# A change to a kernel

A Trainium2 kernel in raw Bass. Each change is traced through the code before it is run; then its result is given, and at the end why.

## The inputs

From the reference program:

~~~python
kernel_name = 'mk_prb_d1_jaxref_r2_6b548a'
_drawn_inputs = setup_inputs
def setup_inputs(seed: int=0):
    np.random.seed(seed)
    _w = jnp.asarray
    def _L0_attn_setup():
        import jax, jax.numpy as jnp
        import numpy as np
        N, B, C = (144, 64, 512)
        H = 16
        P_PER_TASK = 4
        NUM_TASKS = 7
        def _prompt_mask(n, p, num_tasks, dtype):
            P = (num_tasks + 1) * p
            r = jnp.arange(n)[:, None]
            c = jnp.arange(n)[None, :]
            blocked = (c < P) & ~((r < P) & (r >= c // p * p))
            return jnp.where(blocked, -jnp.inf, 0.0).astype(dtype)
        key = jax.random.key(seed)
        k1, k2, k3 = jax.random.split(key, 3)
        x = jax.random.normal(k1, (N, B, C), dtype=jnp.float32)
        Wqkv = jax.random.normal(k2, (3 * C, C), dtype=jnp.float32) * 0.02
        bqkv = jnp.zeros((3 * C,), dtype=jnp.float32)
        Wproj = jax.random.normal(k3, (C, C), dtype=jnp.float32) * 0.02
        bproj = jnp.zeros((C,), dtype=jnp.float32)
        return {'x': x, 'Wqkv': Wqkv, 'bqkv': bqkv, 'Wproj': Wproj, 'bproj': bproj}
    _L0_attn_in = _L0_attn_setup()
    def _L0_ffn_setup():
        import jax, jax.numpy as jnp
        import numpy as np
        FP8_MAX = 448.0
        SCALE = 1.0
        _FP8_DTYPE = getattr(jnp, 'float8_e4m3fn', jnp.float16)
        def quantize_e4m3(t, scale):
            return jnp.clip(t / scale, -FP8_MAX, FP8_MAX).astype(_FP8_DTYPE)
        key = jax.random.key(seed)
        kx, kw = jax.random.split(key)
        B, N, C, F = (8, 2048, 512, 512)
        x = jax.random.normal(kx, (B, N, C), dtype=jnp.float32)
        weight = jax.random.normal(kw, (F, C), dtype=jnp.float32) * 0.02
        bias = jnp.zeros((F,), dtype=jnp.float32)
        return {'x': x, 'weight': weight, 'bias': bias}
    _L0_ffn_in = _L0_ffn_setup()
    _d = {'L0_attn_x': _L0_attn_in['x'], 'L0_attn_Wqkv': _L0_attn_in['Wqkv'], 'L0_attn_bqkv': _L0_attn_in['bqkv'], 'L0_attn_Wproj': _L0_attn_in['Wproj'], 'L0_attn_bproj': _L0_attn_in['bproj'], 'L0_ffn_weight': _L0_ffn_in['weight'], 'L0_ffn_bias': _L0_ffn_in['bias']}
    _x0 = _d['L0_attn_x']
    _d['L0_attn_x'] = jax.random.normal(jax.random.fold_in(jax.random.key(seed), 1), (8, 2048, 512), dtype=_x0.dtype)
    del _x0
    return _d
def setup_inputs(seed=0):
    import zlib
    import numpy as np
    out = dict(_drawn_inputs(seed))
    spreads = {'L0_attn_bqkv': (0.0, 0.1), 'L0_attn_bproj': (0.0, 0.1), 'L0_ffn_bias': (0.0, 0.1)}
    factors = {}
    for name, (base, spread) in spreads.items():
        noise = np.random.default_rng([zlib.crc32(name.encode()), seed]).standard_normal(out[name].shape)
        drawn = base * np.exp(spread * noise) if base else spread * noise
        out[name] = jnp.asarray(drawn.astype(out[name].dtype))
    for name, factor in factors.items():
        out[name] = (out[name] * factor).astype(out[name].dtype)
    return out
~~~

## The kernel

This version passes the check below.

~~~python
from contextlib import ExitStack
import concourse.bass as bass
from concourse import mybir
F32 = mybir.dt.float32
F16 = mybir.dt.float16
BF16 = mybir.dt.bfloat16
FP8 = mybir.dt.float8e4
I32 = mybir.dt.int32
ALU = mybir.AluOpType
ACT = mybir.ActivationFunctionType
AX_X = mybir.AxisListType.X
AX_XY = mybir.AxisListType.XY
P = 128
N = 8
B = 2048
C = 512
H = 16
D = C // H
KC = C // P
QKV = 3 * C
EPS = 1e-5
PROMPT = 4
TILES = N * B // P
PAIR = 2 * N
QUAD = 4 * C
UNITS = 12
FP8_MAX = 448.0
CHIP_FP8_MAX = 240.0
L_STATS, L_CENTRE, L_NORM, L_KV, L_Q, L_FIRST, L_QK, L_SHIFT, L_SOFT, L_PV, L_SUM, L_RES, L_SPLIT, L_LIN, L_PROJ = \
    1, 2, 3, 4, 5, 7, 8, 9, 10, 11, 12, 12, 13, 14, 15
XT, OT, PRODS = 4, 2, 4
def units_before(n):
    g, r = n // N, n % N
    return UNITS * g + r + max(0, r - 4)
def keys_of(n):
    return PROMPT if n % N < PROMPT else N
def key_units(n):
    return [(units_before(n) + q, 4 * q) for q in range(1 if n % N < PROMPT else 2)]
def heavy_count(i, n):
    return i * N + (n // N) * 4 + max(0, n % N - 3)
def last_unit(n):
    return units_before(n + 1) - 1
def tile_count(i, n):
    return i * PAIR + (n + 1)
def ring_count(i, n, size):
    return i * (PAIR // size) + n // size + 1
def unit_count(i, u):
    return i * (2 * UNITS) + (u + 1)
def after(eng, sem, count):
    if not isinstance(count, int) or count > 0:
        eng.wait_ge(sem, count)
LATE_SUM, LATE_PV = TILES - 5, TILES - 2
def tile(i, n):
    return i * PAIR + n
def live(i, j, lag):
    return not isinstance(i, int) or 0 <= i * PAIR + j - lag < TILES
def at(i, j, first_slot):
    return isinstance(i, int) and (i, j) == (0, first_slot)
def run_slots(eng, slot):
    for j in range(PAIR):
        slot(0, j)
    for i in range(1, TILES // PAIR):
        for j in range(PAIR):
            slot(i, j)
    for j in range(PAIR):
        slot(TILES // PAIR, j)
def attention_and_fp8_linear(nc, x, Wqkv, bqkv, Wproj, bproj, Wffn, bffn, out):
    x_v = x.rearrange("n (i two b) c -> n i two b c", two=2, b=P)
    out_v = out.rearrange("n (i two b) c -> n i two b c", two=2, b=P)
    with ExitStack() as ctx:
        def sb(name, shape, dt):
            return ctx.enter_context(nc.sbuf_tensor(name, shape, dt))
        def bank(name):
            return ctx.enter_context(nc.psum_tensor(name, [P, 512], F32))
        def sem(name):
            return ctx.enter_context(nc.semaphore(name))
        wqkv_hi = sb("wqkv_hi", [P, KC, QKV], F16)
        wqkv_lo = sb("wqkv_lo", [P, KC, QKV], F16)
        wproj_hi = sb("wproj_hi", [P, KC, C], F16)
        wproj_lo = sb("wproj_lo", [P, KC, C], F16)
        wffn_q = sb("wffn_q", [P, KC, C], BF16)
        out_bias_rows = sb("out_bias_rows", [P, C], BF16)
        q_bias = sb("q_bias", [P, C], F32)
        k_bias = sb("k_bias", [P, C], F32)
        v_bias_col = sb("v_bias_col", [P, KC], F32)
        bqkv_nat = sb("bqkv_nat", [P, QKV // P], F32)
        ones = sb("ones", [P, P], BF16)
        ident = sb("ident", [P, P], F32)
        amax = sb("amax", [P, 8], F32)
        scale = sb("scale", [P, 2], F32)
        unscale = sb("unscale", [P, 2], F32)
        exponent = sb("exponent", [P, 2], I32)
        exp_scale = sb("exp_scale", [P, 1], F32)
        out_scale = sb("out_scale", [P, 1], F32)
        out_unscale = sb("out_unscale", [P, 1], F32)
        minus_half = sb("minus_half", [P, 1], F32)
        xn = sb("xn", [P, 4, C], F32)
        xs = sb("xs", [P, 4, C], F32)
        stats = sb("stats", [P, 6], F32)
        mean_var = sb("mean_var", [P, 2, 2], F32)
        minus_mean = sb("minus_mean", [P, 1], F32)
        var_eps = sb("var_eps", [P, 1], F32)
        rstd = sb("rstd", [P, 2, 1], F32)
        x16 = sb("x16", [P, 2, 2 * C], F16)
        x8 = sb("x8", [P, 2, C], FP8)
        xT = sb("xT", [P, XT, 2 * KC, P], F16)
        xT8 = sb("xT8", [P, PAIR, KC // 2, P], F16)
        kv = sb("kv", [P, 2 * 2 * N * C], F32)
        k_all = kv[:, 0:2 * N * C].rearrange("p (g m c) -> p g m c", g=2, m=N)
        v_all = kv[:, 2 * N * C:4 * N * C].rearrange("p (g c m) -> p g c m", g=2, m=N)
        linear16 = sb("linear16", [P, C], F16)
        prod_qk = sb("prod_qk", [P, 5, C], F32)
        q_first = sb("q_first", [P, C], F32)
        scores = sb("scores", [P, 2, H, N], F32)
        row_max = sb("row_max", [P, 2, H], F32)
        shifted = sb("shifted", [P, 2, H, N], F32)
        exps = sb("exps", [P, 4, H, N], F32)
        row_sum = sb("row_sum", [P, H], F32)
        inv_sum = sb("inv_sum", [P, 4, H], F32)
        probs = sb("probs", [P, 2, H, N], F32)
        prod_pv = sb("prod_pv", [P, PRODS, QUAD], F32)
        o_nat = sb("o_nat", [P, 2, C], F32)
        o16 = sb("o16", [P, 2, 2 * C], F16)
        oT = sb("oT", [P, OT, 2 * KC, P], F16)
        projected = sb("projected", [P, C], F32)
        k_ps, v_ps, lin_ps, proj_ps = (bank(n) for n in ("k_ps", "v_ps", "lin_ps", "proj_ps"))
        q_ps = tuple(bank(f"q_ps{k}") for k in range(4))
        wqkv_nat = kv[:, 0:6144].rearrange("p (j c) -> p j c", c=C)
        wproj_nat = kv[:, 6144:8192].rearrange("p (j c) -> p j c", c=C)
        wffn_nat = kv[:, 8192:10240]
        clipped = kv[:, 10240:12288]
        half_w = kv[:, 12288:14336]
        q_small = kv[:, 14336:14848].bitcast(FP8)
        q_half_small = kv[:, 14848:15360].bitcast(FP8)
        q_half = kv[:, 15360:15872].bitcast(FP8)
        diagonals = kv[:, 15872:16064].bitcast(BF16).rearrange("p (a n) -> p a n", n=P)
        bo_all, bffn_all = (prod_pv[:, 0, k * C:(k + 1) * C] for k in range(2))
        bias_rest = prod_pv[:, 1, 0:C]
        bias_parts = [prod_pv[:, 1, C + k * (C // 2):C + (k + 1) * (C // 2)].bitcast(BF16) for k in range(3)]
        wk_loaded = sem("wk_loaded")
        wv_loaded = sem("wv_loaded")
        wq_loaded = sem("wq_loaded")
        wproj_loaded = sem("wproj_loaded")
        wffn_loaded = sem("wffn_loaded")
        bqkv_loaded = sem("bqkv_loaded")
        bq_loaded = sem("bq_loaded")
        bk_loaded = sem("bk_loaded")
        v_bias_loaded = sem("v_bias_loaded")
        out_biases_loaded = sem("out_biases_loaded")
        consts_set = sem("consts_set")
        ident_ready = sem("ident_ready")
        amax_steps = sem("amax_steps")
        amax_parts = sem("amax_parts")
        amax_ready = sem("amax_ready")
        scale_steps = sem("scale_steps")
        scales_ready = sem("scales_ready")
        bias_steps = sem("bias_steps")
        bias_rows_ready = sem("bias_rows_ready")
        k_bias_ready = sem("k_bias_ready")
        q_bias_ready = sem("q_bias_ready")
        banks_opened = sem("banks_opened")
        o_split_seen, oT_free_seen, x_hi_q_seen, xT8_free_seen, x_lo_seen, xT_free_seen = (
            sem(n) for n in ("o_split_seen", "oT_free_seen", "x_hi_q_seen", "xT8_free_seen", "x_lo_seen", "xT_free_seen"))
        out_biases_scaled = sem("out_biases_scaled")
        out_bias_summed = sem("out_bias_summed")
        v_bias_split = sem("v_bias_split")
        v_bias_projected = sem("v_bias_projected")
        wffn_clipped = sem("wffn_clipped")
        wffn_halved = sem("wffn_halved")
        q_half_ready = sem("q_half_ready")
        small_ready = sem("small_ready")
        diagonals_ready = sem("diagonals_ready")
        wffn_transposed = sem("wffn_transposed")
        wffn_ready = sem("wffn_ready")
        w_transposed = sem("w_transposed")
        w_hi_ready = sem("w_hi_ready")
        w_ready = sem("w_ready")
        x_loaded = [sem(f"x_loaded{k}") for k in range(4)]
        res_loaded = [sem(f"res_loaded{k}") for k in range(4)]
        y_stored = [sem(f"y_stored{k}") for k in range(4)]
        xT_moved = [sem(f"xT_moved{k}") for k in range(XT)]
        xT8_moved = [sem(f"xT8_moved{k}") for k in range(2)]
        oT_moved = [sem(f"oT_moved{k}") for k in range(OT)]
        stats_ready = sem("stats_ready")
        mean_var_ready = sem("mean_var_ready")
        minus_mean_ready = sem("minus_mean_ready")
        centred_ready = sem("centred_ready")
        var_ready = sem("var_ready")
        rstd_ready = sem("rstd_ready")
        xn_ready = sem("xn_ready")
        x_hi_q_ready = sem("x_hi_q_ready")
        x_lo_ready = sem("x_lo_ready")
        k_preset, q_preset, proj_preset = (sem(n) for n in ("k_preset", "q_preset", "proj_preset"))
        q_summed, k_summed, v_summed, lin_summed = (
            sem(n) for n in ("q_summed", "k_summed", "v_summed", "lin_summed"))
        k_kept, v_kept, lin_rounded = (sem(n) for n in ("k_kept", "v_kept", "lin_rounded"))
        qk_multiplied = sem("qk_multiplied")
        q_copied = sem("q_copied")
        first_key_multiplied = sem("first_key_multiplied")
        qk_reduced = sem("qk_reduced")
        max_ready = sem("max_ready")
        shifted_ready = sem("shifted_ready")
        exps_ready = sem("exps_ready")
        sum_ready = sem("sum_ready")
        inv_ready = sem("inv_ready")
        probs_ready = sem("probs_ready")
        pv_multiplied = sem("pv_multiplied")
        pv_summed = sem("pv_summed")
        o_hi_ready = sem("o_hi_ready")
        o_lo_ready = sem("o_lo_ready")
        proj_summed = sem("proj_summed")
        proj_scaled = sem("proj_scaled")
        y_ready = sem("y_ready")
        late_pv_multiplied, late_o_lo_ready, late_y_ready = (
            sem(n) for n in ("late_pv_multiplied", "late_o_lo_ready", "late_y_ready"))
        def proj_bank(t):
            return q_ps[0] if t >= LATE_SUM and t % 2 else proj_ps
        banks = (lin_ps, proj_ps, k_ps, v_ps, *q_ps)
        N_PARTS = 4 * KC
        def part_bank(w):
            return banks[(KC + w) % len(banks)]
        def part_place(w):
            what, c = w // KC, w % KC
            if what == 3:
                return wproj_hi, wproj_lo, c, 0, 1
            return wqkv_hi, wqkv_lo, c, (C, 2 * C, 0)[what], 0
        block = ctx.enter_context(nc.Block())
        @block.sync
        def _(sp):
            sp.dma_start(wffn_nat.rearrange("p (j c) -> p j c", c=C),
                         Wffn.rearrange("(j p) c -> p j c", p=P)).then_inc(wffn_loaded, 16)
            Wqkv_v = Wqkv.rearrange("(j p) c -> p j c", p=P)
            sp.dma_start(wqkv_nat[:, KC:2 * KC], Wqkv_v[:, KC:2 * KC]).then_inc(wk_loaded, 16)
            sp.dma_start(wqkv_nat[:, 2 * KC:3 * KC], Wqkv_v[:, 2 * KC:3 * KC]).then_inc(wv_loaded, 16)
            sp.dma_start(wqkv_nat[:, 0:KC], Wqkv_v[:, 0:KC]).then_inc(wq_loaded, 16)
            sp.dma_start(wproj_nat, Wproj.rearrange("(j p) c -> p j c", p=P)).then_inc(wproj_loaded, 16)
            sp.dma_start(bqkv_nat[:, :], bqkv.rearrange("(p j) -> p j", p=P)).then_inc(bqkv_loaded, 16)
            sp.dma_start(k_bias[:, :], bqkv[C:2 * C].partition_broadcast(P)).then_inc(bk_loaded, 16)
            sp.dma_start(q_bias[:, :], bqkv[0:C].partition_broadcast(P)).then_inc(bq_loaded, 16)
            with nc.allow_non_contiguous_dma(reason="512 numbers, once"):
                sp.dma_start(v_bias_col[:, :], bqkv[2 * C:3 * C].rearrange("(k p) -> p k", p=P)).then_inc(v_bias_loaded, 16)
            sp.dma_start(bo_all, bproj.partition_broadcast(P)).then_inc(out_biases_loaded, 16)
            sp.dma_start(bffn_all, bffn.partition_broadcast(P)).then_inc(out_biases_loaded, 16)
            def slot(i, j):
                if live(i, j, 0):
                    n = j
                    after(sp, x_lo_ready, tile_count(i, n - 4))
                    sp.dma_start(xn[:, n % 4, :], x_v[n % N, i, n // N]).then_inc(x_loaded[n % 4], 16)
                if live(i, j, L_RES):
                    n = j - L_RES
                    after(sp, y_stored[n % 4], 16 * (ring_count(i, n, 4) - 1))
                    sp.dma_start(xs[:, n % 4, :],
                                 x_v[n % N, i + n // PAIR, (n // N) % 2]).then_inc(res_loaded[n % 4], 16)
                if at(i, j, L_SPLIT):
                    sp.wait_ge(v_bias_projected, 1)
                if live(i, j, L_SPLIT):
                    n = j - L_SPLIT
                    if tile(i, n) >= LATE_PV:
                        sp.wait_ge(late_o_lo_ready, tile(i, n) - LATE_PV + 1)
                    else:
                        after(sp, o_lo_ready, tile_count(i, n))
                    sp.sem_inc(o_split_seen, 1)
                    after(sp, proj_summed, tile_count(i, n - OT))
                    sp.sem_inc(oT_free_seen, 1)
                    sp.dma_start_transpose(oT[:, n % OT, :, :], o16[:, n % 2, :]).then_inc(oT_moved[n % OT], 16)
                if live(i, j, L_NORM):
                    n = j - L_NORM
                    after(sp, x_hi_q_ready, tile_count(i, n))
                    sp.sem_inc(x_hi_q_seen, 1)
                    after(sp, lin_summed, tile_count(i, n - 12))
                    sp.sem_inc(xT8_free_seen, 1)
                    sp.dma_start_transpose(xT8[:, n % PAIR, :, :],
                                           x8[:, n % 2, :].bitcast(F16)).then_inc(xT8_moved[n % 2], 16)
                    after(sp, x_lo_ready, tile_count(i, n))
                    sp.sem_inc(x_lo_seen, 1)
                    after(sp, q_summed, tile_count(i, n - XT))
                    sp.sem_inc(xT_free_seen, 1)
                    sp.dma_start_transpose(xT[:, n % XT, :, :], x16[:, n % 2, :]).then_inc(xT_moved[n % XT], 16)
                if live(i, j, L_PROJ):
                    n = j - L_PROJ
                    if tile(i, n) >= LATE_SUM:
                        sp.wait_ge(late_y_ready, tile(i, n) - LATE_SUM + 1)
                    else:
                        after(sp, y_ready, tile_count(i, n))
                    sp.dma_start(out_v[n % N, i + n // PAIR, (n // N) % 2],
                                 xs[:, n % 4, :]).then_inc(y_stored[n % 4], 16)
            run_slots(sp, slot)
            for k in range(4):
                sp.wait_ge(y_stored[k], 16 * (TILES // 4))
        @block.gpsimd
        def _(pool):
            nc.gpsimd.memset(ident[:, :], 0.0).then_inc(consts_set, 1)
            pool.wait_ge(consts_set, 1)
            nc.gpsimd.affine_select(out=ident[:, :], in_=ident[:, :], compare_op=ALU.not_equal, fill=1.0,
                                    base=0, pattern=[[-1, P]], channel_multiplier=1).then_inc(ident_ready, 1)
            nc.gpsimd.memset(ones[:, :], 1.0).then_inc(consts_set, 1)
            nc.gpsimd.memset(minus_half[:, :], -0.5).then_inc(consts_set, 1)
            nc.gpsimd.memset(out_bias_rows[:, :], 0.0).then_inc(consts_set, 1)
            pool.wait_ge(amax_parts, 1)
            nc.gpsimd.partition_all_reduce(amax[:, 6:8], amax[:, 4:6], P,
                                           bass.bass_isa.ReduceOp.max).then_inc(amax_ready, 1)
            def split_into_rows(b, rows):
                hi, mid, low = bias_parts
                nc.gpsimd.tensor_copy(hi, b).then_inc(bias_steps, 1)
                pool.wait_ge(bias_steps, 2)
                nc.gpsimd.tensor_tensor(bias_rest, b, hi, ALU.subtract).then_inc(bias_steps, 1)
                pool.wait_ge(bias_steps, 3)
                nc.gpsimd.tensor_copy(mid, bias_rest).then_inc(bias_steps, 1)
                pool.wait_ge(bias_steps, 4)
                nc.gpsimd.tensor_tensor(bias_rest, bias_rest, mid, ALU.subtract).then_inc(bias_steps, 1)
                pool.wait_ge(bias_steps, 5)
                nc.gpsimd.tensor_copy(low, bias_rest).then_inc(bias_steps, 1)
                pool.wait_ge(bias_steps, 6)
                pool.wait_ge(consts_set, 4)
                for k, part in enumerate((hi, mid, low)):
                    nc.gpsimd.tensor_copy(rows[32 * k:32 * k + 1, :], part[32 * k:32 * k + 1, :]).then_inc(bias_rows_ready, 1)
                    pool.wait_ge(bias_rows_ready, k + 1)
            pool.wait_ge(scales_ready, 1)
            pool.wait_ge(bk_loaded, 16)
            nc.gpsimd.tensor_scalar(k_bias[:, :], k_bias[:, :], scale[:, 0:1], 1.0, ALU.mult, ALU.mult).then_inc(k_bias_ready, 1)
            pool.wait_ge(bq_loaded, 16)
            nc.gpsimd.tensor_scalar(q_bias[:, :], q_bias[:, :], scale[:, 0:1], 1.0, ALU.mult, ALU.mult).then_inc(q_bias_ready, 1)
            pool.wait_ge(out_biases_loaded, 32)
            nc.gpsimd.tensor_tensor(bo_all, bo_all, bffn_all, ALU.add).then_inc(bias_steps, 1)
            pool.wait_ge(bias_steps, 1)
            nc.gpsimd.tensor_scalar(bo_all, bo_all, out_unscale[:, 0:1], 1.0, ALU.mult,
                                    ALU.mult).then_inc(out_biases_scaled, 1)
            def probabilities(i, n):
                keys = keys_of(n)
                after(pool, inv_ready, tile_count(i, n))
                after(pool, pv_multiplied, unit_count(i, last_unit(n - 2)))
                nc.gpsimd.tensor_tensor(probs[:, n % 2, :, 0:keys], exps[:, n % 4, :, 0:keys],
                                        inv_sum[:, n % 4, :].unsqueeze(2).broadcast_to([P, H, keys]),
                                        ALU.mult).then_inc(probs_ready, 1)
            def low_half_of_o(i, n):
                after(pool, o_hi_ready, tile_count(i, n))
                nc.gpsimd.tensor_tensor(o16[:, n % 2, C:2 * C], o_nat[:, n % 2, :], o16[:, n % 2, 0:C],
                                        ALU.subtract).then_inc(o_lo_ready, 1)
            def products(i, n, u, m0):
                v = v_all[:, (n // N) % 2, :, m0:m0 + 4].rearrange("p (h d) m -> p h d m", d=D)
                p = probs[:, n % 2, :, m0:m0 + 4].unsqueeze(2).broadcast_to([P, H, D, 4])
                o = prod_pv[:, u % PRODS, :].rearrange("p (h d m) -> p h d m", d=D, m=4)
                after(pool, probs_ready, tile_count(i, n))
                after(pool, v_kept, tile_count(i, N * (n // N) + m0 + 3))
                after(pool, pv_summed, unit_count(i, u - PRODS))
                nc.gpsimd.tensor_tensor(o, v, p, ALU.mult).then_inc(pv_multiplied, 1)
            def slot(i, j):
                if at(i, j, L_SOFT):
                    pool.wait_ge(out_bias_summed, 1)
                    split_into_rows(bo_all, out_bias_rows)
                if live(i, j, L_SPLIT) and tile(i, j - L_SPLIT) == LATE_SUM:
                    low_half_of_o(i, j - L_SPLIT)
                if live(i, j, L_PV):
                    n = j - L_PV
                    if tile(i, n) < TILES - 1:
                        probabilities(i, n)
                    if tile(i, n) == LATE_PV:
                        probabilities(i, n + 1)
                    products(i, n, *key_units(n)[0])
                if live(i, j, L_SHIFT):
                    n = j - L_SHIFT
                    keys = keys_of(n)
                    after(pool, max_ready, tile_count(i, n))
                    after(pool, exps_ready, tile_count(i, n - 2))
                    nc.gpsimd.tensor_tensor(shifted[:, n % 2, :, 0:keys], scores[:, n % 2, :, 0:keys],
                                            row_max[:, n % 2, :].unsqueeze(2).broadcast_to([P, H, keys]),
                                            ALU.subtract).then_inc(shifted_ready, 1)
                if live(i, j, L_SPLIT) and tile(i, j - L_SPLIT) < LATE_PV and tile(i, j - L_SPLIT) != LATE_SUM:
                    low_half_of_o(i, j - L_SPLIT)
                if live(i, j, L_CENTRE):
                    n = j - L_CENTRE
                    after(pool, var_ready, tile_count(i, n))
                    after(pool, xn_ready, tile_count(i, n - 2))
                    nc.gpsimd.tensor_tensor(rstd[:, n % 2, :], var_eps[:, :], minus_half[:, :],
                                            ALU.pow).then_inc(rstd_ready, 1)
                if live(i, j, L_NORM):
                    n = j - L_NORM
                    after(pool, x_hi_q_ready, tile_count(i, n))
                    nc.gpsimd.tensor_tensor(x16[:, n % 2, C:2 * C], xn[:, n % 4, :], x16[:, n % 2, 0:C],
                                            ALU.subtract).then_inc(x_lo_ready, 1)
                if live(i, j, L_PV) and tile(i, j - L_PV) < LATE_PV:
                    n = j - L_PV
                    for unit in key_units(n)[1:]:
                        products(i, n, *unit)
                if live(i, j, L_FIRST) and keys_of(j - L_FIRST) == N:
                    n = j - L_FIRST
                    after(pool, q_copied, heavy_count(i, n))
                    after(pool, k_kept, tile_count(i, N * (n // N)))
                    after(pool, qk_reduced, unit_count(i, units_before(n - 1)))
                    nc.gpsimd.tensor_tensor(prod_qk[:, 0, :], q_first[:, :], k_all[:, (n // N) % 2, 0, :],
                                            ALU.mult).then_inc(first_key_multiplied, 1)
                if live(i, j, L_PROJ) and tile(i, j - L_PROJ) < LATE_SUM:
                    n = j - L_PROJ
                    after(pool, proj_scaled, tile_count(i, n))
                    after(pool, res_loaded[n % 4], 16 * ring_count(i, n, 4))
                    nc.gpsimd.tensor_tensor(xs[:, n % 4, :], xs[:, n % 4, :], projected[:, :],
                                            ALU.add).then_inc(y_ready, 1)
            run_slots(pool, slot)
        @block.scalar
        def _(act):
            act.wait_ge(ident_ready, 1)
            for a, factor in enumerate((1.0, 2.0, -2.0)):
                nc.scalar.activation(diagonals[:, a, :], ident[:, :], ACT.Copy, scale=factor).then_inc(diagonals_ready, 1)
            act.wait_ge(wffn_clipped, 1)
            nc.scalar.activation(q_small, clipped, ACT.Copy, saturate=False).then_inc(small_ready, 1)
            nc.scalar.activation(q_half_small, clipped, ACT.Copy, scale=0.5, saturate=False).then_inc(small_ready, 1)
            for c in range(KC):
                act.wait_ge(wffn_transposed, c + 1)
                nc.scalar.activation(wffn_q[:, c, :], banks[c][:, :], ACT.Copy).then_inc(wffn_ready, 1)
            act.wait_ge(scales_ready, 1)
            def high_parts(first, last):
                for w in range(first, last):
                    hi, _, c, col, which = part_place(w)
                    act.wait_ge(w_transposed, w + 1)
                    nc.scalar.activation(hi[:, c, col:col + 512], part_bank(w)[:, :], ACT.Copy,
                                         scale=scale[:, which:which + 1]).then_inc(w_hi_ready, 1)
            high_parts(0, 2 * KC)
            def preset_q(i, n):
                after(act, qk_multiplied, unit_count(i, last_unit(n - 4)))
                nc.scalar.activation(q_ps[n % 4][:, :], q_bias[:, :], ACT.Copy).then_inc(q_preset, 1)
            def slot(i, j):
                if at(i, j, L_NORM):
                    high_parts(2 * KC, N_PARTS)
                if at(i, j, L_KV):
                    act.wait_ge(banks_opened, 1)
                    act.wait_ge(k_bias_ready, 1)
                    nc.scalar.activation(k_ps[:, :], k_bias[:, :], ACT.Copy).then_inc(k_preset, 1)
                    act.wait_ge(q_bias_ready, 1)
                if live(i, j, L_SOFT):
                    n = j - L_SOFT
                    keys = keys_of(n)
                    after(act, shifted_ready, tile_count(i, n))
                    after(act, probs_ready, tile_count(i, n - 4))
                    nc.scalar.activation(exps[:, n % 4, :, 0:keys], shifted[:, n % 2, :, 0:keys], ACT.Exp,
                                         scale=exp_scale[:, 0:1]).then_inc(exps_ready, 1)
                if live(i, j, L_FIRST) and keys_of(j - L_FIRST) == N:
                    n = j - L_FIRST
                    after(act, q_summed, tile_count(i, n))
                    after(act, first_key_multiplied, heavy_count(i, n - 1))
                    nc.scalar.activation(q_first[:, :], q_ps[n % 4][:, :], ACT.Copy).then_inc(q_copied, 1)
                if live(i, j, L_Q):
                    preset_q(i, j - L_Q)
                if live(i, j, L_CENTRE):
                    n = j - L_CENTRE
                    r = n % 2
                    after(act, mean_var_ready, tile_count(i, n))
                    after(act, rstd_ready, tile_count(i, n - 1))
                    nc.scalar.activation(var_eps[:, :], mean_var[:, r, 1:2], ACT.Copy, bias=EPS).then_inc(var_ready, 1)
                    after(act, centred_ready, tile_count(i, n - 1))
                    nc.scalar.activation(minus_mean[:, :], mean_var[:, r, 0:1], ACT.Copy,
                                         scale=-1.0).then_inc(minus_mean_ready, 1)
                if live(i, j, L_SPLIT):
                    n = j - L_SPLIT
                    after(act, pv_summed, unit_count(i, last_unit(n)))
                    after(act, oT_moved[n % OT], 16 * (ring_count(i, n, OT) - 1))
                    after(act, oT_moved[(n - 2) % OT], 16 * ring_count(i, n - 2, OT))
                    nc.scalar.activation(o16[:, n % 2, 0:C], o_nat[:, n % 2, :], ACT.Copy).then_inc(o_hi_ready, 1)
                if live(i, j, L_NORM):
                    n = j - L_NORM
                    after(act, centred_ready, tile_count(i, n))
                    after(act, rstd_ready, tile_count(i, n))
                    nc.scalar.activation(xn[:, n % 4, :], xn[:, n % 4, :], ACT.Copy,
                                         scale=rstd[:, n % 2, :]).then_inc(xn_ready, 1)
                if live(i, j, L_CENTRE):
                    n = j - L_CENTRE
                    after(act, minus_mean_ready, tile_count(i, n))
                    nc.scalar.activation(xn[:, n % 4, :], xn[:, n % 4, :], ACT.Identity,
                                         bias=minus_mean[:, 0:1]).then_inc(centred_ready, 1)
                if live(i, j, L_NORM):
                    n = j - L_NORM
                    after(act, xn_ready, tile_count(i, n))
                    after(act, xT_moved[(n - 2) % XT], 16 * ring_count(i, n - 2, XT))
                    after(act, xT8_moved[n % 2], 16 * (ring_count(i, n, 2) - 1))
                    nc.scalar.activation(x16[:, n % 2, 0:C], xn[:, n % 4, :], ACT.Copy)
                    nc.scalar.activation(x8[:, n % 2, :], xn[:, n % 4, :], ACT.Copy,
                                         saturate=False).then_inc(x_hi_q_ready, 1)
                if live(i, j, L_PROJ) and tile(i, j - L_PROJ) < LATE_SUM:
                    n = j - L_PROJ
                    after(act, proj_summed, tile_count(i, n))
                    after(act, y_ready, tile_count(i, n - 1))
                    nc.scalar.activation(projected[:, :], proj_ps[:, :], ACT.Copy,
                                         scale=out_scale[:, 0:1]).then_inc(proj_scaled, 1)
                if live(i, j, L_LIN):
                    n = j - L_LIN
                    after(act, lin_summed, tile_count(i, n))
                    after(act, proj_preset, tile_count(i, n - 1))
                    nc.scalar.activation(linear16[:, :], lin_ps[:, :], ACT.Copy).then_inc(lin_rounded, 1)
                    if at(i, j, L_LIN):
                        act.wait_ge(out_bias_summed, 1)
                    after(act, lin_rounded, tile_count(i, n))
                    if tile(i, n) > LATE_SUM + 1:
                        act.wait_ge(late_y_ready, tile(i, n) - LATE_SUM - 1)
                    elif tile(i, n) == LATE_SUM:
                        act.wait_ge(qk_multiplied, unit_count(i, last_unit(n + 1)))
                    else:
                        after(act, proj_scaled, min(tile_count(i, n - 1), LATE_SUM))
                    nc.scalar.activation(proj_bank(tile(i, n))[:, :], linear16[:, :], ACT.Copy,
                                         scale=out_unscale[:, 0:1]).then_inc(proj_preset, 1)
                if live(i, j, L_KV):
                    n = j - L_KV
                    g = n // N
                    after(act, k_summed, tile_count(i, n))
                    after(act, qk_multiplied, unit_count(i, UNITS * (g - 1) - 1))
                    nc.scalar.activation(k_all[:, g % 2, n % N, :], k_ps[:, :], ACT.Copy).then_inc(k_kept, 1)
                if live(i, j, L_KV) and live(i, j + 1, L_KV):
                    after(act, k_kept, tile_count(i, j - L_KV))
                    nc.scalar.activation(k_ps[:, :], k_bias[:, :], ACT.Copy).then_inc(k_preset, 1)
                if live(i, j, L_KV):
                    n = j - L_KV
                    g = n // N
                    after(act, v_summed, tile_count(i, n))
                    after(act, pv_multiplied, unit_count(i, UNITS * (g - 1) - 1))
                    nc.scalar.activation(v_all[:, g % 2, :, n % N], v_ps[:, :], ACT.Copy).then_inc(v_kept, 1)
            run_slots(act, slot)
        @block.tensor
        def _(pe):
            pe.wait_ge(ident_ready, 1)
            pe.wait_ge(diagonals_ready, 3)
            pe.wait_ge(small_ready, 2)
            pe.wait_ge(q_half_ready, 1)
            for c in range(KC):
                for o in range(KC):
                    src = slice(o * C + c // 2 * 2 * P + c % 2, o * C + (c // 2 + 1) * 2 * P, 2)
                    for a, part in enumerate((q_small, q_half, q_half_small)):
                        last = nc.tensor.matmul(banks[c][:, o * P:(o + 1) * P], part[:, src], diagonals[:, a, :],
                                                start=a == 0, stop=a == 2)
                last.then_inc(wffn_transposed, 1)
            for w in range(N_PARTS):
                _, _, c, col, which = part_place(w)
                if w % KC == 0:
                    pe.wait_ge((wk_loaded, wv_loaded, wq_loaded, wproj_loaded)[w // KC], 16)
                if len(banks) - KC <= w < len(banks):
                    pe.wait_ge(wffn_ready, w - (len(banks) - KC) + 1)
                if w >= len(banks):
                    pe.wait_ge(w_ready, w - len(banks) + 1)
                for o in range(4):
                    nat = wproj_nat[:, o, :] if which else wqkv_nat[:, col // P + o, :]
                    last = nc.tensor.transpose(part_bank(w)[:, o * P:(o + 1) * P], nat[:, c * P:(c + 1) * P],
                                               ident[:, :])
                last.then_inc(w_transposed, 1)
            def split_products(acc, t, w_hi, w_lo, col, first=True):
                parts = [(c, w, c) for c in range(KC) for w in (w_hi, w_lo)] + [(KC + c, w_hi, c) for c in range(KC)]
                for k, (tc, w, c) in enumerate(parts):
                    last = nc.tensor.matmul(acc[:, :], t[:, tc, :], w[:, c, col:col + 512],
                                            start=first and k == 0, stop=k == len(parts) - 1,
                                            skip_group_check=not first)
                return last
            def wait_for_lin(i, j):
                if live(i, j, L_LIN):
                    n = j - L_LIN
                    after(pe, xT8_moved[n % 2], 16 * ring_count(i, n, 2))
                    after(pe, lin_rounded, tile_count(i, n - 1))
            def linear(i, j):
                if live(i, j, L_LIN):
                    n = j - L_LIN
                    if live(i, j, L_PROJ) and tile(i, j - L_PROJ) >= LATE_SUM:
                        wait_for_lin(i, j)
                    x8_pairs = xT8[:, n % PAIR, :, :].bitcast(FP8).rearrange("p j (t e) -> p j t e", e=2)
                    for c in range(KC):
                        last_one = nc.tensor.matmul(lin_ps[:, :], x8_pairs[:, c // 2, :, c % 2], wffn_q[:, c, :],
                                                    start=c == 0, stop=c == KC - 1)
                    last_one.then_inc(lin_summed, 1)
            def slot(i, j):
                if at(i, j, L_KV):
                    pe.wait_ge(w_ready, N_PARTS)
                    for b in (k_ps, *q_ps):
                        last = nc.tensor.matmul(b[:, :], wqkv_hi[:, 0, 0:P], wqkv_hi[:, 0, 0:512], start=True, stop=True)
                    last.then_inc(banks_opened, 1)
                if at(i, j, L_KV + 1):
                    pe.wait_ge(v_bias_split, 1)
                    split_products(proj_ps, oT[:, 0, :, :], wproj_hi, wproj_lo, 0).then_inc(v_bias_projected, 1)
                if at(i, j, L_PROJ):
                    pe.wait_ge(bias_rows_ready, 3)
                late = live(i, j, L_PROJ) and tile(i, j - L_PROJ) >= LATE_SUM
                if late:
                    linear(i, j)
                if live(i, j, L_PROJ):
                    n = j - L_PROJ
                    acc = proj_bank(tile(i, n))
                    after(pe, oT_moved[n % OT], 16 * ring_count(i, n, OT))
                    after(pe, proj_preset, tile_count(i, n))
                    if not late:
                        wait_for_lin(i, j)
                    nc.tensor.matmul(acc[:, :], ones[:, :], out_bias_rows[:, :], start=False, stop=False,
                                     skip_group_check=True)
                    split_products(acc, oT[:, n % OT, :, :], wproj_hi, wproj_lo, 0, first=False).then_inc(proj_summed, 1)
                if live(i, j, L_LIN) and not live(i, j, L_PROJ):
                    wait_for_lin(i, j)
                if not late:
                    linear(i, j)
                if live(i, j, L_KV):
                    n = j - L_KV
                    t = xT[:, n % XT, :, :]
                    after(pe, xT_moved[n % XT], 16 * ring_count(i, n, XT))
                    after(pe, k_preset, tile_count(i, n))
                    split_products(k_ps, t, wqkv_hi, wqkv_lo, C, first=False).then_inc(k_summed, 1)
                    after(pe, v_kept, tile_count(i, n - 1))
                    split_products(v_ps, t, wqkv_hi, wqkv_lo, 2 * C).then_inc(v_summed, 1)
                if live(i, j, L_Q):
                    n = j - L_Q
                    after(pe, q_preset, tile_count(i, n))
                    split_products(q_ps[n % 4], xT[:, n % XT, :, :], wqkv_hi, wqkv_lo, 0,
                                   first=False).then_inc(q_summed, 1)
            run_slots(pe, slot)
        @block.vector
        def _(dve):
            dve.wait_ge(wffn_loaded, 16)
            nc.vector.tensor_scalar(clipped, wffn_nat, CHIP_FP8_MAX, -CHIP_FP8_MAX, ALU.min,
                                    ALU.max).then_inc(wffn_clipped, 1)
            nc.vector.tensor_scalar(half_w, wffn_nat, 0.5, FP8_MAX / 2, ALU.mult, ALU.min).then_inc(wffn_halved, 1)
            dve.wait_ge(wffn_halved, 1)
            nc.vector.tensor_scalar(q_half, half_w, -FP8_MAX / 2, None, ALU.max, saturate=False).then_inc(q_half_ready, 1)
            for a, (loaded, place) in enumerate(((wk_loaded, KC), (wv_loaded, 2 * KC), (wq_loaded, 0))):
                dve.wait_ge(loaded, 16)
                nc.vector.tensor_reduce(amax[:, a:a + 1], wqkv_nat[:, place:place + KC].rearrange("p j c -> p (j c)"),
                                        AX_X, ALU.max, apply_absolute_value=True).then_inc(amax_steps, 1)
            dve.wait_ge(wproj_loaded, 16)
            nc.vector.tensor_reduce(amax[:, 5:6], wproj_nat.rearrange("p j c -> p (j c)"), AX_X, ALU.max,
                                    apply_absolute_value=True).then_inc(amax_steps, 1)
            dve.wait_ge(bqkv_loaded, 16)
            nc.vector.tensor_reduce(amax[:, 3:4], bqkv_nat[:, :], AX_X, ALU.max,
                                    apply_absolute_value=True).then_inc(amax_steps, 1)
            dve.wait_ge(amax_steps, 3)
            nc.vector.tensor_reduce(amax[:, 4:5], amax[:, 0:3], AX_X, ALU.max).then_inc(amax_steps, 1)
            dve.wait_ge(amax_steps, 6)
            nc.vector.scalar_tensor_tensor(out=amax[:, 4:5], in0=amax[:, 3:4], scalar=1.0 / 256,
                                           in1=amax[:, 4:5], op0=ALU.mult, op1=ALU.max).then_inc(amax_parts, 1)
            dve.wait_ge(amax_ready, 1)
            nc.vector.tensor_scalar(amax[:, 6:8], amax[:, 6:8], 2.0 ** -50, None, ALU.max).then_inc(scale_steps, 1)
            dve.wait_ge(scale_steps, 1)
            nc.vector.tensor_scalar(exponent[:, :], amax[:, 6:8].bitcast(I32), 0x7F800000, None,
                                    ALU.bitwise_and).then_inc(scale_steps, 1)
            dve.wait_ge(scale_steps, 2)
            nc.vector.tensor_scalar(scale[:, :].bitcast(I32), exponent[:, :], -1.0, 259.0 * 2 ** 23,
                                    ALU.mult, ALU.add).then_inc(scale_steps, 1)
            nc.vector.tensor_scalar(unscale[:, :].bitcast(I32), exponent[:, :], 5.0 * 2 ** 23, None,
                                    ALU.subtract).then_inc(scale_steps, 1)
            dve.wait_ge(scale_steps, 4)
            nc.vector.tensor_tensor(out_scale[:, :], unscale[:, 0:1], unscale[:, 1:2], ALU.mult).then_inc(scale_steps, 1)
            nc.vector.tensor_tensor(out_unscale[:, :], scale[:, 0:1], scale[:, 1:2], ALU.mult).then_inc(scale_steps, 1)
            nc.vector.scalar_tensor_tensor(out=exp_scale[:, :], in0=unscale[:, 0:1], scalar=float(D) ** -0.5,
                                           in1=unscale[:, 0:1], op0=ALU.mult, op1=ALU.mult).then_inc(scales_ready, 1)
            def low_parts(first, last):
                for w in range(first, last):
                    hi, lo, c, col, which = part_place(w)
                    dve.wait_ge(w_hi_ready, w + 1)
                    nc.vector.scalar_tensor_tensor(out=lo[:, c, col:col + 512], in0=part_bank(w)[:, :],
                                                   scalar=scale[:, which:which + 1], in1=hi[:, c, col:col + 512],
                                                   op0=ALU.mult, op1=ALU.subtract).then_inc(w_ready, 1)
            low_parts(0, KC)
            def scores_of_unit(i, n, u, m0):
                after(dve, q_summed, tile_count(i, n))
                after(dve, k_kept, tile_count(i, N * (n // N) + m0 + 3))
                after(dve, qk_reduced, unit_count(i, u - 1))
                shared = keys_of(n) == N and m0 == 0
                row, m1 = (0, m0 + 1) if shared else (1, m0)
                k = k_all[:, (n // N) % 2, m1:m0 + 4, :]
                qb = q_ps[n % 4][:, :].unsqueeze(1).broadcast_to([P, m0 + 4 - m1, C])
                nc.vector.tensor_tensor(prod_qk[:, 1:1 + m0 + 4 - m1, :], qb, k, ALU.mult).then_inc(qk_multiplied, 1)
                after(dve, qk_multiplied, unit_count(i, u))
                if shared:
                    after(dve, first_key_multiplied, heavy_count(i, n))
                after(dve, shifted_ready, tile_count(i, n - 2))
                nc.vector.tensor_reduce(scores[:, n % 2, :, m0:m0 + 4].rearrange("p h m -> p m h"),
                                        prod_qk[:, row:row + 4, :].rearrange("p m (h d) -> p m h d", d=D), AX_X,
                                        ALU.add).then_inc(qk_reduced, 1)
            def softmax_sum(i, n):
                keys = keys_of(n)
                after(dve, exps_ready, tile_count(i, n))
                after(dve, inv_ready, tile_count(i, n - 1))
                nc.vector.tensor_reduce(row_sum[:, :], exps[:, n % 4, :, 0:keys], AX_X, ALU.add).then_inc(sum_ready, 1)
                after(dve, sum_ready, tile_count(i, n))
                after(dve, probs_ready, tile_count(i, n - 4))
                nc.vector.reciprocal(inv_sum[:, n % 4, :], row_sum[:, :]).then_inc(inv_ready, 1)
            def late_products(i, n):
                u, m0 = key_units(n)[1]
                v = v_all[:, (n // N) % 2, :, m0:m0 + 4].rearrange("p (h d) m -> p h d m", d=D)
                p = probs[:, n % 2, :, m0:m0 + 4].unsqueeze(2).broadcast_to([P, H, D, 4])
                o = prod_pv[:, u % PRODS, :].rearrange("p (h d m) -> p h d m", d=D, m=4)
                dve.wait_ge(probs_ready, tile_count(i, n))
                dve.wait_ge(v_kept, tile_count(i, N * (n // N) + m0 + 3))
                dve.wait_ge(pv_summed, unit_count(i, u - PRODS))
                nc.vector.tensor_tensor(o, v, p, ALU.mult).then_inc(late_pv_multiplied, 1)
            def late_low_half_of_o(i, n):
                dve.wait_ge(o_hi_ready, tile_count(i, n))
                nc.vector.tensor_tensor(o16[:, n % 2, C:2 * C], o_nat[:, n % 2, :], o16[:, n % 2, 0:C],
                                        ALU.subtract).then_inc(late_o_lo_ready, 1)
            def late_sum(i, n):
                dve.wait_ge(proj_summed, tile_count(i, n))
                dve.wait_ge(res_loaded[n % 4], 16 * ring_count(i, n, 4))
                nc.vector.scalar_tensor_tensor(out=xs[:, n % 4, :], in0=proj_bank(tile(i, n))[:, :], scalar=out_scale[:, 0:1],
                                               in1=xs[:, n % 4, :], op0=ALU.mult, op1=ALU.add).then_inc(late_y_ready, 1)
            def slot(i, j):
                if at(i, j, L_NORM):
                    low_parts(KC, N_PARTS)
                if at(i, j, L_KV):
                    dve.wait_ge(v_bias_loaded, 16)
                    v_bias = v_bias_col[:, :].unsqueeze(2).broadcast_to([P, KC, P])
                    dve.wait_ge(scales_ready, 1)
                    nc.vector.tensor_scalar(oT[:, 0, 0:KC, :], v_bias, scale[:, 0:1], None, ALU.mult).then_inc(scale_steps, 1)
                    dve.wait_ge(scale_steps, 7)
                    nc.vector.scalar_tensor_tensor(out=oT[:, 0, KC:2 * KC, :], in0=v_bias,
                                                   scalar=scale[:, 0:1], in1=oT[:, 0, 0:KC, :],
                                                   op0=ALU.mult, op1=ALU.subtract).then_inc(v_bias_split, 1)
                if at(i, j, L_KV + 1):
                    dve.wait_ge(v_bias_projected, 1)
                    dve.wait_ge(out_biases_scaled, 1)
                    nc.vector.tensor_tensor(bo_all, proj_ps[:, :], bo_all, ALU.add).then_inc(out_bias_summed, 1)
                if live(i, j, L_STATS):
                    n = j - L_STATS
                    after(dve, x_loaded[n % 4], 16 * ring_count(i, n, 4))
                    after(dve, mean_var_ready, tile_count(i, n - 1))
                    nc.vector.bn_stats(stats[:, :], xn[:, n % 4, :]).then_inc(stats_ready, 1)
                    after(dve, minus_mean_ready, tile_count(i, n - 2))
                    after(dve, stats_ready, tile_count(i, n))
                if live(i, j, L_SUM) and tile(i, j - L_SUM) in (LATE_PV - 2, LATE_PV - 1):
                    softmax_sum(i, j - L_SUM + 2)
                if live(i, j, L_SUM) and tile(i, j - L_SUM) == LATE_PV:
                    late_sum(i, j - L_SUM - 3)
                    late_products(i, j - L_SUM)
                    late_products(i, j - L_SUM + 1)
                if live(i, j, L_SUM) and tile(i, j - L_SUM) == LATE_PV + 1:
                    late_sum(i, j - L_SUM - 3)
                    late_low_half_of_o(i, j - L_SUM - 1)
                if live(i, j, L_SUM):
                    n = j - L_SUM
                    units = len(key_units(n))
                    place = units_before(n) % PRODS
                    if tile(i, n) >= LATE_PV:
                        late = tile(i, n) - LATE_PV
                        dve.wait_ge(pv_multiplied, TILES // PAIR * 2 * UNITS - 3 + late)
                        dve.wait_ge(late_pv_multiplied, late + 1)
                    else:
                        after(dve, pv_multiplied, unit_count(i, last_unit(n)))
                    after(dve, o_lo_ready, tile_count(i, n - 2))
                    nc.vector.tensor_reduce(o_nat[:, n % 2, :],
                                            prod_pv[:, place:place + units, :].rearrange("p q (c m) -> p c q m", m=4),
                                            AX_XY, ALU.add).then_inc(pv_summed, units)
                if live(i, j, L_STATS):
                    n = j - L_STATS
                    nc.vector.bn_aggr(mean_var[:, n % 2, :], stats[:, :]).then_inc(mean_var_ready, 1)
                if live(i, j, L_QK):
                    n = j - L_QK
                    scores_of_unit(i, n, *key_units(n)[0])
                if live(i, j, L_SOFT) and tile(i, j - L_SOFT) < LATE_PV:
                    softmax_sum(i, j - L_SOFT)
                if live(i, j, L_QK):
                    n = j - L_QK
                    keys = keys_of(n)
                    for u, m0 in key_units(n)[1:]:
                        scores_of_unit(i, n, u, m0)
                    after(dve, qk_reduced, unit_count(i, last_unit(n)))
                    nc.vector.tensor_reduce(row_max[:, n % 2, :], scores[:, n % 2, :, 0:keys], AX_X,
                                            ALU.max).then_inc(max_ready, 1)
                if live(i, j, L_SUM) and tile(i, j - L_SUM) == TILES - 1:
                    n = j - L_SUM
                    late_low_half_of_o(i, n)
                    for t in range(n - 2, n + 1):
                        late_sum(i, t)
            run_slots(dve, slot)
_INS = ['L0_attn_x', 'L0_attn_Wqkv', 'L0_attn_bqkv', 'L0_attn_Wproj', 'L0_attn_bproj', 'L0_ffn_weight', 'L0_ffn_bias']
def kernel(**inputs):
    import numpy as np
    import concourse.bacc as bacc
    from concourse.bass_utils import run_bass_kernel_spmd
    nc = bacc.Bacc("TRN2", target_bir_lowering=False, num_devices=1)
    arrays, args = {}, []
    for name in _INS:
        a = np.ascontiguousarray(inputs[name])
        arrays[f"in_{name}"] = a
        args.append(nc.dram_tensor(f"in_{name}", a.shape, mybir.dt.from_np(a.dtype), kind="ExternalInput").ap())
    shape = inputs['L0_attn_x'].shape
    args.append(nc.dram_tensor("out", shape, F32, kind="ExternalOutput").ap())
    attention_and_fp8_linear(nc, *args)
    r = run_bass_kernel_spmd(nc, [arrays], core_ids=[0])
    return r.results[0]["out"]
~~~

## The check

Each version is built for the chip and then run in the instruction-level simulator with its race detector on. The run must end, and the outputs must be finite and agree with the reference within bounds. A version can fail by a data race, a semaphore race, a deadlock, NaN or inf, wrong values, a read of memory that it has not written, or a refusal by the build. The simulator fills memory that was never written with NaN and refuses most reads of bytes that still belong to an earlier tile.

## Change 1, to the kernel above

~~~diff
--- before.py
+++ after.py
@@ -27,7 +27,7 @@
 FP8_MAX = 448.0
 CHIP_FP8_MAX = 240.0
 L_STATS, L_CENTRE, L_NORM, L_KV, L_Q, L_FIRST, L_QK, L_SHIFT, L_SOFT, L_PV, L_SUM, L_RES, L_SPLIT, L_LIN, L_PROJ = \
-    1, 2, 3, 4, 5, 7, 8, 9, 10, 11, 12, 12, 13, 14, 15
+    1, 2, 3, 4, 5, 6, 7, 8, 9, 10, 11, 11, 12, 13, 14
 XT, OT, PRODS = 4, 2, 4
 def units_before(n):
     g, r = n // N, n % N
@@ -433,13 +433,6 @@
                     after(act, probs_ready, tile_count(i, n - 4))
                     nc.scalar.activation(exps[:, n % 4, :, 0:keys], shifted[:, n % 2, :, 0:keys], ACT.Exp,
                                          scale=exp_scale[:, 0:1]).then_inc(exps_ready, 1)
-                if live(i, j, L_FIRST) and keys_of(j - L_FIRST) == N:
-                    n = j - L_FIRST
-                    after(act, q_summed, tile_count(i, n))
-                    after(act, first_key_multiplied, heavy_count(i, n - 1))
-                    nc.scalar.activation(q_first[:, :], q_ps[n % 4][:, :], ACT.Copy).then_inc(q_copied, 1)
-                if live(i, j, L_Q):
-                    preset_q(i, j - L_Q)
                 if live(i, j, L_CENTRE):
                     n = j - L_CENTRE
                     r = n % 2
@@ -474,6 +467,13 @@
                     nc.scalar.activation(x16[:, n % 2, 0:C], xn[:, n % 4, :], ACT.Copy)
                     nc.scalar.activation(x8[:, n % 2, :], xn[:, n % 4, :], ACT.Copy,
                                          saturate=False).then_inc(x_hi_q_ready, 1)
+                if live(i, j, L_FIRST) and keys_of(j - L_FIRST) == N:
+                    n = j - L_FIRST
+                    after(act, q_summed, tile_count(i, n))
+                    after(act, first_key_multiplied, heavy_count(i, n - 1))
+                    nc.scalar.activation(q_first[:, :], q_ps[n % 4][:, :], ACT.Copy).then_inc(q_copied, 1)
+                if live(i, j, L_Q):
+                    preset_q(i, j - L_Q)
                 if live(i, j, L_PROJ) and tile(i, j - L_PROJ) < LATE_SUM:
                     n = j - L_PROJ
                     after(act, proj_summed, tile_count(i, n))
@@ -713,6 +713,7 @@
                     nc.vector.bn_stats(stats[:, :], xn[:, n % 4, :]).then_inc(stats_ready, 1)
                     after(dve, minus_mean_ready, tile_count(i, n - 2))
                     after(dve, stats_ready, tile_count(i, n))
+                    nc.vector.bn_aggr(mean_var[:, n % 2, :], stats[:, :]).then_inc(mean_var_ready, 1)
                 if live(i, j, L_SUM) and tile(i, j - L_SUM) in (LATE_PV - 2, LATE_PV - 1):
                     softmax_sum(i, j - L_SUM + 2)
                 if live(i, j, L_SUM) and tile(i, j - L_SUM) == LATE_PV:
@@ -736,9 +737,6 @@
                     nc.vector.tensor_reduce(o_nat[:, n % 2, :],
                                             prod_pv[:, place:place + units, :].rearrange("p q (c m) -> p c q m", m=4),
                                             AX_XY, ALU.add).then_inc(pv_summed, units)
-                if live(i, j, L_STATS):
-                    n = j - L_STATS
-                    nc.vector.bn_aggr(mean_var[:, n % 2, :], stats[:, :]).then_inc(mean_var_ready, 1)
                 if live(i, j, L_QK):
                     n = j - L_QK
                     scores_of_unit(i, n, *key_units(n)[0])
~~~

### Trace

1. Hunks.
- Hunk 1: L_FIRST through L_PROJ each drop by one (L_FIRST 6, L_QK 7, L_SHIFT 8, L_SOFT 9, L_PV 10, L_SUM/L_RES 11, L_SPLIT 12, L_LIN 13, L_PROJ 14). L_STATS..L_Q stay 1..5.
- Hunks 2/3: on ACT, the `q_first` copy and `preset_q` move from before the centre block to after the x16/x8 copies (`q_ps`, `q_summed`, `q_copied`, `q_preset`, `qk_multiplied`).
- Hunks 4/5: on DVE, `bn_aggr` moves up to follow `bn_stats` (`stats`, `mean_var`).

2. `bn_aggr`. It follows `after(dve, stats_ready, tile_count(i, n))` and `minus_mean_ready` for n-2; `var_eps` of tile n-2 precedes that `minus_mean` copy on ACT. Both waits stay directly ahead of it. Closed.

3. Key dependency. With s the slot number, key m is kept in ACT slot m+4, at the slot's end. Tile 0's scores need key 3: DVE slot 7 waits `k_kept` ≥ 4, produced in ACT slot 7. Does ACT slot 7 need DVE slot 7's scores first? It needs exps of tile -2, `mean_var` of tile 5 (DVE slot 6), `preset_q` of tile 2 (nothing), `k_summed` of tile 3. No cycle. Tile 4, second unit, needs key 7: DVE slot 11, ACT slot 11. ACT slot 11 runs exps of tile 2 (Pool shift slot 10), `q_first` of tile 5, and `preset_q` of tile 6, waiting for `qk_multiplied` of tile 2 (DVE slot 9). All earlier.

4. General slot s on ACT before the k copy of tile s-4.
- exps s-9: `shifted` from Pool slot s-1; `probs_ready` s-13, Pool slot s-3.
- o16 high of s-12: `pv_summed` from DVE slot s-1.
- `q_first` s-6: `q_summed` from PE slot s-1, which ends with q of s-6, needing `q_preset` from ACT slot s-1. `first_key_multiplied` of the prior heavy tile, Pool slot s-1 or earlier.
- preset s-5: `qk_multiplied` of s-9, DVE slot s-2.
- `projected` s-14: PE slot s, needing `proj_preset` from ACT slot s-1, oT from SP slot s-2, `lin_rounded` s-14 from slot s-1.
- k copy: `qk_multiplied` up to the end of group g-2. For n=16, slot 20: tile 7, DVE slot 14. v: `pv_multiplied` tile 7, Pool slot 17.
PE slot s's k needs xT of s-4, SP slot s-1, behind `q_summed` s-8 (PE slot s-3) and `lin_summed` s-16 (PE slot s-3). Nothing in ACT slot s needs DVE slot s.

5. Pool slot s. Probabilities s-10 need `inv_ready` from DVE slot s-1. Products need `v_kept`: tile 0 in slot 10 needs v 3 (ACT slot 7); tile 4 in slot 14 needs v 7 (slot 11). Shift s-8: max from DVE slot s-1. rstd s-2 and x_lo s-3: ACT slot s, ahead of the moved blocks. First key s-6: `q_copied` from ACT slot s, and `qk_reduced` of tile s-7's first unit, DVE slot s. DVE slot s before that unit: stats s-1; `minus_mean` s-3 (ACT s-1); pv sum s-11 (Pool s-1), `o_lo_ready` s-13 (Pool s-1); `first_key_multiplied` s-7 (Pool s-1); `k_kept` from ACT slot s. ACT slot s needs from Pool slot s nothing: `rstd_ready` s-3 and `y_ready` s-15 come from slot s-1. Acyclic.

6. PSUM bank `q_ps[n % 4]`. ACT reads it for `q_first`, DVE for scores. For heavy tile 4, DVE's multiply waits only `q_summed` and `k_kept`; `first_key_multiplied` is awaited after the multiply. The Trainium skill, "PSUM — Partial Sum Buffer", counts ACT-read against DVE-read on one bank as a collision. Is the DVE read ordered after the copy? Copy of tile 4: ACT slot 10. DVE's first unit waits `k_kept` ≥ 4 only, ACT slot 7. Other DVE waits ahead, in slot 11: `minus_mean_ready` tile 8, ACT slot 10, now issued before the moved copy; pv sum of tile 0, Pool slot 10's products, which precede the first-key product and need `inv_ready` from DVE slot 9. In DVE slot 10: tile 3's scores (`k_kept` 4, `q_summed` 4), `softmax_sum` of tile 1 needing exps from the head of ACT slot 10. `mean_var`/`x_loaded` of tile 10: SP waits `x_lo_ready` tile 6, Pool slot 9. `shifted_ready` comes after the multiply. None passes through the copy.

7. Before the change: copy of tile 4 at the head of ACT slot 11; DVE slot 12 waited `minus_mean_ready` tile 9, ACT slot 11, issued after the copy. That wait ordered the two reads, ACT's queue being strict FIFO. Now the copy sits behind that increment, and the link is gone. Tile 5: DVE slot 12 follows tile 4's second unit, which waits `k_kept` 8, ACT slot 11, after tile 5's copy: ordered. Tile 6: copy in ACT slot 12, DVE slot 13 waits `minus_mean` of slot 12, before the copy; `o_lo_ready` tile 0 (Pool slot 12, before first-key) rests on `o_hi` earlier in ACT slot 12. Unordered again, as with tile 4.

8. Remaining. `preset_q` overwriting bank n%4: waits DVE's last multiply of n-4; the copy of n-4 is earlier on ACT and upstream of that tile's reduce. `bo_all` in `prod_pv` is split at Pool slot 9, before products in slot 10. The tail shifts uniformly: last tile 127+14 < 144.

9. Weighing. No deadlock, counts agree. The two unordered reads of `q_ps[0]` for tile 4 by ACT and DVE form a PSUM bank conflict; values are unaffected if the detector ignores read pairs. Forecast: data race.

Verdict before the run: it fails with a data race (chance of passing: 33 in 100).

### Result

The version failed with a data race.

~~~text
PsumBankConflict: PSUM bank conflict (core 0): DVE READ(q_ps0) and the earlier Activation READ(q_ps0) both use PSUM bank 4, partitions 0-31, and nothing orders them: the earlier instruction is Activation instruction #103 and engine DVE is only synchronized with Activation instructions through #98.
Prior Instruction I-6026 : ACT Activation wait:S[q_summed]>=5 out=[dt.float32@q_first_set:[[512, 128], [1, 512]]] in=[dt.float32@q_ps0_set:[[512, 128], [1, 512]], 0, 1, 0] func=ActivationFunctionType.Copy  update:S[q_copied]++1
Current Instruction I-19370 : DVE TensorTensor wait:S[qk_reduced]>=4 out=[dt.float32@prod_qk_set+512:[[2560, 128], [1, 1536]]] in=[dt.float32@q_ps0_set:[[512, 128], [0, 3], [1, 512]], dt.float32@kv_set+512:[[16384, 128], [1, 1536]]] op=AluOpType.mult  update:S[qk_multiplied]++1
~~~

## Trying a fix

Step 6 found it, and step 7 adds tile 6. `q_summed` >= 5 marks ACT's copy for tile 4; `qk_reduced` >= 4 marks DVE's unit 4, on `q_ps0`; #98 precedes copy #103. DVE's shared multiply must wait for `q_copied`, which covers every heavy tile.

~~~diff
--- before.py
+++ after.py
@@ -655,4 +655,6 @@
                 shared = keys_of(n) == N and m0 == 0
                 row, m1 = (0, m0 + 1) if shared else (1, m0)
+                if shared:
+                    after(dve, q_copied, heavy_count(i, n))
                 k = k_all[:, (n // N) % 2, m1:m0 + 4, :]
                 qb = q_ps[n % 4][:, :].unsqueeze(1).broadcast_to([P, m0 + 4 - m1, C])
~~~

The new wait puts each heavy tile's ACT read of its bank before DVE's first read. The copy of tile n is in ACT slot n+6, the multiply in DVE slot n+7, so no cycle forms. `heavy_count` is the count Pool already awaits, and a later `q_copied` increment follows the counted ones through `first_key_multiplied`. A second conflict hidden behind the first, perhaps near the tail, is the remaining risk; it looks small. Chance of passing: 90 in 100.

The patched version passed the check.

The pass confirms that the new wait removes the reported bank conflict, and no second fault showed; the patched version was not run on a chip. The patch cures the fault and gives up only a possible overlap of the two reads. In the cause, "must wait for `q_copied`" is too strong: awaiting `first_key_multiplied` before the multiply would also order the pair, since Pool waits for `q_copied` first.

## Why change 1 failed

The rule comes from the Trainium skill, "PSUM — Partial Sum Buffer": two engines may not access one bank and quadrant at once, reads against reads included. Before the change, ACT's later `minus_mean` copy in the same slot lent the pair its order, through DVE's wait for `minus_mean_ready`. A run on a chip would be harmed whenever the reads overlap: the same page reports a collision error and wrong data (not run on a chip).

The trace in hindsight. The forecast of a data race was right, and steps 6 and 7 decided it by the real cause.

Step 6 is false in "waits only `q_summed` and `k_kept`": the multiply also waits `qk_reduced` for unit u-1, as the message prints. That reduce, tile 3's, does not depend on the copy, so the finding stands.

The result settles step 9's doubt: the detector does report read pairs. Its "values are unaffected" cannot be carried to the chip, where the skill reports wrong data. The tile 6 conflict of step 7 recounts correctly (not run by itself); the patched version lacks it, since the new wait covers every tile with eight keys.

To carry over. When an instruction that reads or writes a PSUM bank moves within its engine's slot or changes lag, list every other engine that reads or writes that bank in the same quadrant and find the waits that order each pair. An order that came from an unrelated semaphore is lost once the instruction moves behind that semaphore's increment, unless another wait still orders the pair, as `k_kept` does for tile 5.
